# A change to a kernel

A Trainium2 kernel in raw Bass. Each change is traced through the code before it is run; then its result is given, and at the end why.

## The inputs

From the reference program:

~~~python
kernel_name = 'mk_gnn_preln_d1_gnn_r8_22fb17'
_drawn_inputs = setup_inputs
def setup_inputs(seed: int=0):
    np.random.seed(seed)
    _w = jnp.asarray
    def _rec_inputs():
        import jax
        import jax.numpy as jnp
        _gk = jax.random.key(seed)
        x = -0.000202 + 1 * jax.random.normal(jax.random.fold_in(_gk, 1), (12500, 128), jnp.float32)
        src = jax.random.randint(jax.random.fold_in(_gk, 2), (200000,), 0, 12500, jnp.int32)
        dst = jax.random.randint(jax.random.fold_in(_gk, 3), (200000,), 0, 12500, jnp.int32)
        _o = jnp.argsort(dst, stable=True)
        src = src[_o]
        dst = dst[_o]
        edge_attr_32 = 0.000196303 + 1.00016 * jax.random.normal(jax.random.fold_in(_gk, 11), (200000, 32), jnp.float32)
        return (x, src, dst, edge_attr_32)
    x, src, dst, edge_attr_32 = _rec_inputs()
    def _L0_gnn_setup():
        import jax, jax.numpy as jnp
        import numpy as np
        N, E = (6250, 100000)
        D_IN, HID, H, C, E_DIM = (128, 128, 4, 32, 32)
        key = jax.random.key(seed)
        ks = jax.random.split(key, 16)
        def lin(k, fan_in, fan_out):
            return jax.random.normal(k, (fan_in, fan_out), jnp.float32) / np.sqrt(fan_in)
        return {'x': jax.random.normal(ks[0], (N, D_IN), jnp.float32), 'edge_index': jax.random.randint(ks[1], (2, E), 0, N, jnp.int32), 'edge_attr': jax.random.normal(ks[2], (E, E_DIM), jnp.float32), 'Wq': lin(ks[3], D_IN, HID), 'bq': jnp.zeros((HID,), jnp.float32), 'Wk': lin(ks[4], D_IN, HID), 'bk': jnp.zeros((HID,), jnp.float32), 'Wv': lin(ks[5], D_IN, HID), 'bv': jnp.zeros((HID,), jnp.float32), 'We': lin(ks[6], E_DIM, HID), 'Wskip': lin(ks[7], D_IN, HID), 'bskip': jnp.zeros((HID,), jnp.float32), 'W1': lin(ks[8], HID, HID), 'b1': jnp.zeros((HID,), jnp.float32), 'W2': lin(ks[9], HID, HID), 'b2': jnp.zeros((HID,), jnp.float32)}
    _L0_gnn_all = _L0_gnn_setup()
    _L0_gnn_in = {k: v for k, v in _L0_gnn_all.items() if k in ('Wq', 'bq', 'Wk', 'bk', 'Wv', 'bv', 'We', 'Wskip', 'bskip', 'W1', 'b1', 'W2', 'b2')}
    del _L0_gnn_all
    return {'x': x, 'src': src, 'dst': dst, 'edge_attr_32': edge_attr_32, 'L0_gnn_Wq': _L0_gnn_in['Wq'], 'L0_gnn_bq': _L0_gnn_in['bq'], 'L0_gnn_Wk': _L0_gnn_in['Wk'], 'L0_gnn_bk': _L0_gnn_in['bk'], 'L0_gnn_Wv': _L0_gnn_in['Wv'], 'L0_gnn_bv': _L0_gnn_in['bv'], 'L0_gnn_We': _L0_gnn_in['We'], 'L0_gnn_Wskip': _L0_gnn_in['Wskip'], 'L0_gnn_bskip': _L0_gnn_in['bskip'], 'L0_gnn_W1': _L0_gnn_in['W1'], 'L0_gnn_b1': _L0_gnn_in['b1'], 'L0_gnn_W2': _L0_gnn_in['W2'], 'L0_gnn_b2': _L0_gnn_in['b2']}
def setup_inputs(seed=0):
    import zlib
    import numpy as np
    out = dict(_drawn_inputs(seed))
    spreads = {'L0_gnn_bq': (0.0, 0.275),
     'L0_gnn_bk': (0.0, 0.8),
     'L0_gnn_bv': (0.0, 0.1),
     'L0_gnn_bskip': (0.0, 0.1),
     'L0_gnn_b1': (0.0, 0.1),
     'L0_gnn_b2': (0.0, 0.1)}
    factors = {}
    for name, (base, spread) in spreads.items():
        noise = np.random.default_rng([zlib.crc32(name.encode()), seed]).standard_normal(out[name].shape)
        drawn = base * np.exp(spread * noise) if base else spread * noise
        out[name] = jnp.asarray(drawn.astype(out[name].dtype))
    for name, factor in factors.items():
        out[name] = (out[name] * factor).astype(out[name].dtype)
    return out
~~~

## The kernel

This version passes the check below. Parts that the changes do not touch are left out, as marked.

~~~python
from contextlib import ExitStack
import concourse.bass as bass
from concourse import mybir
F32 = mybir.dt.float32
I32 = mybir.dt.int32
ALU = mybir.AluOpType
ACT = mybir.ActivationFunctionType
AX = mybir.AxisListType
EngineType = mybir.EngineType
P = 128
N, E, D, H, A = 12500, 200000, 128, 4, 32
C = D // H
CW = C + 1
NB = -(-N // P)
NT = -(-E // P)
GI = 4
BI = 32
GB = BI // GI
NBATCH = -(-(NT + NB - 1) // BI)
NI = NBATCH * BI
NC = NI // P
NG = NI // GI
SLOTS = 4
RING = 2 * GB
LAG = GB + GB // 2
PAD = 1 << 14
BIG = 1.0e30
SCALE = float(C) ** -0.5
EPS_LN, EPS_SUM = 1e-5, 1e-16
TAIL0 = (NBATCH - 4) * BI - NB
NTAIL = NI - (NBATCH - 4) * BI + NB
CB = 7
NCH = NB // CB
def wait(engine, semaphore, value):
    if not isinstance(value, int) or value > 0:
        engine.wait_ge(semaphore, value)
def wait_apart(engine, reached, *waits):
    for semaphore, value in waits:
        if not isinstance(value, int):
            engine.to_reg(value)
    engine.wait_ge(reached, 1)
    for semaphore, value in waits:
        wait(engine, semaphore, value)
def live(group):
    return not isinstance(group, int) or 0 <= group < NG
def index_and_nodes(nc, x, src, dst, attr, wq, bq, wk, bk, wv, bv, wskip, bskip, dram, qt, acc, ident, brow):
    kv_dram, skip_dram, dst_dram, src_dram, tag_dram, pen_dram, cp_dram, erec_dram, brow_dram, tail_dram = dram
    NQ = 4 * D
    FULL = (NT // P) * P
    REST = E // P - FULL
    LAST = E - (FULL + REST) * P
    with ExitStack() as ctx:
        def sb(name, shape, dt=F32):
            return ctx.enter_context(nc.sbuf_tensor(name, shape, dt))
        def sem(name):
            return ctx.enter_context(nc.semaphore(name))
        flat, used = acc[:].rearrange("p b f -> p (b f)"), [0]
        def part(shape):
            at, size = used[0], shape[0] * shape[1]
            used[0] += size
            return flat[:, at:at + size].rearrange("p (a b) -> p a b", a=shape[0])
        xs = sb("xs", [P, 2, CB, D])
        w4 = sb("w4", [P, NQ])
        bias4 = sb("bias4", [P, NQ])
        stats = sb("stats", [P, 2, CB, 6])
# ... lines 66 to 76 stand in the diff
        si_i = sb("si_i", [P, NC, P], I32)
        di = part([NC, P])
        si = part([NC, P])
        ndl = sb("ndl", [P, NC, P])
        tag = part([NC, P])
        tagp = part([NC, P])
        tagn = part([NC, P])
        lastd = sb("lastd", [P, NC])
        kint = sb("kint", [P, NB], I32)
        kf = sb("kf", [P, NB])
        k128 = sb("k128", [P, NB])
        iint = sb("iint", [P, NC], I32)
        ifl = sb("ifl", [P, NC])
        cmp1 = part([NB, NC])
        cmp2 = part([NC, NB])
        cnt = sb("cnt", [P, NB])
        start = sb("start", [P, NB])
        ones = sb("ones", [P, P])
        bsum = sb("bsum", [P, NC])
        bf = sb("bf", [P, NC])
        b128 = sb("b128", [P, NC])
        tf = sb("tf", [P, NC])
        ti = sb("ti", [P, NC], I32)
        cp = sb("cp", [P, 2, NC])
        cpx = sb("cpx", [NC, 2, 4, H, CW])
        bti = sb("bti", [NC, P], I32)
        cap = sb("cap", [1, 1])
        erec = sb("erec", [P, NC, 4, 2 * BI], I32)
        with ExitStack() as pctx:
            def pb(name, shape):
                return pctx.enter_context(nc.psum_tensor(name, shape, F32))
# ... lines 108 to 113 stand in the diff
            d_in, s_in = sem("d_in"), sem("s_in")
            scratch_out = sem("scratch_out")
            di_in, si_in = sem("di_in"), sem("si_in")
# ... lines 117 to 228 stand in the diff
                done = [0]
                def link(ins):
                    done[0] += 1
                    ins.then_inc(chain, 1)
                    dve.wait_ge(chain, done[0])
                V.memset(eps[:], EPS_LN)
                dve.wait_ge(iotas, 2)
                V.tensor_copy(kf[:], kint[:])
                link(V.tensor_copy(ifl[:], iint[:]))
                dve.wait_ge(d_in, 48)
                V.tensor_copy(lastd[:], dt_i[:, :, P - 1])
                link(V.tensor_scalar(k128[:], kf[:], float(P), None, ALU.mult))
# ... lines 241 to 333 stand in the diff
                V.tensor_copy(bti[:], p_i[0:NC, 0:P]).then_inc(small_sb, 1)
                dve.wait_ge(caps, 2)
                for d in range(2):
                    dve.wait_ge(small_ps, 2 + d)
# ... lines 338 to 367 stand in the diff
                pe.wait_ge(consts, 3)
# ... lines 369 to 400 stand in the diff
    TURNS = NG // UNR
    PENS = H + 1
    STEPS_LEFT = LAG + 1
    with ExitStack() as ctx:
        def sb(name, shape, dt=F32):
            return ctx.enter_context(nc.sbuf_tensor(name, shape, dt))
        def pb(name, shape):
            return ctx.enter_context(nc.psum_tensor(name, shape, F32))
        def sem(name):
            return ctx.enter_context(nc.semaphore(name))
        val = sb("val", [P, RING, GI, H, CW])
# ... lines 412 to 414 left out
        at = sb("at", [P, P])
        st = sb("st", [P, GI, P])
        we4 = sb("we4", [P, GI, D])
        wv = sb("wv", [P, 2, GI, H * CW])
        alpha = sb("alpha", [P, 2, H, BI])
        ex = sb("ex", [P, 2, H, BI])
        erec = sb("erec2", [P, 2, 2 * BI], I32)
# ... lines 422 to 435 left out
        p_e = pb("p_e", [P, 512])
        p_qd = pb("p_qd", [P, 512])
        p_st = pb("p_st", [P, 512])
        p_ag = [pb(f"p_ag{i}", [P, 512]) for i in range(2)]
        p_at = pb("p_at", [P, 512])
        p_al = pb("p_al", [P, 512])
        p_sm = pb("p_sm", [P, 512])
        p_row, p_col, p_m, p_f = p_sm[0:1, 0:P], p_sm[:, P:P + 1], p_sm[0:1, 132:132 + H], p_sm[:, 140:140 + H]
        p_ex = p_al[:, 256:256 + P]
        kv_in = [sem(f"kv_in{i}") for i in range(SLOTS)]
# ... lines 446 to 452 stand in the diff
        al_ps, last_f, row_f, carry_f, z_f, run_f, col_f, cin_f, fwd_done = (
            sem(n) for n in ("al_ps", "last_f", "row_f", "carry_f", "z_f", "run_f", "col_f", "cin_f", "fwd_done"))
        first_b, row_b, z_b, run_b, col_b, cin_b, max_done = (
            sem(n) for n in ("first_b", "row_b", "z_b", "run_b", "col_b", "cin_b", "max_done"))
        diff_done, ext_done, ex_ps, ex_done, m_ps, dm_sub, dm_done, f_ps, f_done = (
            sem(n) for n in ("diff_done", "ext_done", "ex_ps", "ex_done", "m_ps", "dm_sub", "dm_done", "f_ps", "f_done"))
        block = ctx.enter_context(nc.Block())
        def blocks_of(engine, n):
            return nc.values_load_multi_w_load_instructions(
                brow[0:1, bass.ds(GI * n, GI)], engines=[engine], min_val=0, max_val=NB - 1,
# ... lines 463 to 467 left out
        def _(sp):
# ... lines 469 to 481 left out
            def step(turn, s, table, tile0):
# ... lines 483 to 486 left out
                blocks = blocks_of(EngineType.SP, n)
# ... lines 488 to 505 left out
        @block.gpsimd
        def _(pool):
            nc.gpsimd.memset(we4[:], 0.0).then_inc(setup, 1)
            nc.gpsimd.iota(iota_i, pattern=[[1, P]], base=0, channel_multiplier=0).then_inc(setup, 1)
            nc.gpsimd.memset(sel4[:], 0.0).then_inc(setup, 1)
            nc.gpsimd.memset(one[:], 1.0).then_inc(setup, 1)
            nc.gpsimd.memset(zb[:], -BIG).then_inc(setup, 1)
            nc.gpsimd.memset(rf[:], -BIG).then_inc(setup, 1)
            pool.wait_ge(setup, 6)
            nc.gpsimd.tensor_copy(iota_f[:], iota_i).then_inc(setup, 1)
# ... lines 516 to 522 stand in the diff
                batch = ((erec_in[jj], 16 * (turn + 1)),) if s % GB == 0 else ()
                wait_apart(pool, setup, (alpha_done, n - SLOTS + 1), *batch)
                for i in range(GI):
                    t = GI * (s % GB) + i
                    nc.gpsimd.indirect_dma_start(
                        out=kvr[:, s % SLOTS, i, :], out_offset=None, in_=kv_dram,
                        in_offset=bass.IndirectOffsetOnAxis(ap=erec[:, jj, t:t + 1], axis=0)).then_inc(kv_in[s % SLOTS], 16)
            for s in range(UNR):
                step(0, s)
            with pool.Fori(1, TURNS) as turn:
# ... lines 533 to 535 left out
        def _(dve):
            V = nc.vector
            def add_item(turn, s, i, blocks):
# ... lines 539 to 541 left out
                rows = acc[:, bass.ds(blocks[i], 1), :]
# ... lines 543 to 547 left out
                rows = rows.rearrange("p a f -> p (a f)")
                V.tensor_tensor(rows, rows, p_ag[i // 2][:, (i % 2) * 256:(i % 2) * 256 + H * CW], ALU.add).then_inc(acc_done, 1)
            def rescale(turn, s, blocks):
# ... lines 551 to 555 left out
                rows = acc[:, bass.ds(blocks[0], 1), :].rearrange("p a (h c) -> p (a h) c", c=CW)
# ... lines 557 to 610 left out
            def step(turn, s):
# ... lines 612 to 617 left out
                blocks = blocks_of(EngineType.DVE, n - LAG - 1) if live(n - LAG - 1) else None
# ... lines 619 to 648 left out
                if late:
                    add_item(turn, s, 1, blocks)
                softmax(turn, s, 1)
                add_item(turn, s, 3 - late, blocks)
                if here:
                    dve.wait_ge(prod_done, n + 1)
                    if s % GB == 0:
                        wait(dve, al_ps, j - 1)
                    t0 = GI * (s % GB)
                    V.tensor_reduce(alpha[:, jj, :, t0:t0 + GI].rearrange("e h i -> e i h"),
                                    kpart.rearrange("e i (h c) -> e i h c", h=H), axis=AX.X, op=ALU.add).then_inc(alpha_done, 1)
# ... lines 660 to 666 stand in the diff
                for s in range(UNR):
                    step(turn, s)
            for s in range(STEPS_LEFT):
                step(TURNS, s)
        @block.scalar
        def _(act):
            S = nc.scalar
            def one_hots(turn, s):
                n = UNR * turn + s
                if not live(n):
# ... lines 677 to 681 left out
                for i in range(GI):
                    t = BI + GI * (s % GB) + i
                    last = S.activation(onehot[:, slot, i, :], iota_f[:], ACT.Square, bias=erec[:, jj, t:t + 1].bitcast(F32))
# ... lines 685 to 697 left out
            def step(turn, s):
# ... lines 699 to 804 left out
            def step(turn, s):
                softmax(turn, s, 0)
                transposes(turn, s + 1)
                edge_terms(turn, s + 1)
                softmax(turn, s, 1)
                queries(turn, s + 1)
                sums(turn, s - LAG)
                softmax(turn, s, 2)
# ... lines 813 to 826 left out
def output(nc, x, w1, b1, w2, b2, out, dram, acc, ident):
    skip_dram = dram[1]
    WID = 4
    WHOLE = NB // WID
    REST = NB - WHOLE * WID
    BUFS = 4
    TURNS = WHOLE // BUFS
    with ExitStack() as ctx:
        def sb(name, shape, dt=F32):
            return ctx.enter_context(nc.sbuf_tensor(name, shape, dt))
        def sem(name):
            return ctx.enter_context(nc.semaphore(name))
        xs = sb("x3", [P, BUFS, WID, D])
# ... lines 840 to 870 left out
        r0, r1 = WHOLE * WID * P, (NB - 1) * P
# ... lines 872 to 907 left out
            def step(turn, s):
                g = BUFS * turn + s
                w = width(g)
                pool.wait_ge(out_ready, g + 1)
                pool.wait_ge(x_loaded[s], 16 * (turn + 1) + 16 * (w < WID))
                wait(pool, out_stored[s], 16 * turn)
                nc.gpsimd.tensor_tensor(res[:, s, 0:w, :], o[:, s, 0:w, :], xs[:, s, 0:w, :], ALU.add).then_inc(xo_ready, 1)
# ... lines 915 to 952 left out
            def step(turn, s):
                g = BUFS * turn + s
                m = width(g) * P
                act.wait_ge(h1_ps, g + 1)
                S.activation(h1[:, 0:m], p_1[:, 0:m], ACT.Gelu_apprx_tanh, bias=b1s[:, 0:1]).then_inc(h1_sb, 1)
                transposed(g + 1)
                act.wait_ge(h2_ps, g + 1)
                wait(act, y_ps, g)
                S.activation(h2[:, 0:m], p_2[:, 0:m], ACT.Gelu_apprx_tanh, bias=b2s[:, 0:1]).then_inc(h2_sb, 1)
# ... lines 962 to 981 left out
            def step(turn, s):
                g = BUFS * turn + s
                m = width(g) * P
                if m:
                    pe.wait_ge(ot_sb, g + 1)
                    wait(pe, h1_sb, g)
                    T.matmul(p_1[:, 0:m], w1s[:], ot[:, 0:m], start=True, stop=True).then_inc(h1_ps, 1)
                transposes_out(g - 1)
                transposes_in(g + 1, (s + 1) % BUFS)
                if m:
                    pe.wait_ge(h1_sb, g + 1)
                    wait(pe, h2_sb, g)
                    T.matmul(p_2[:, 0:m], w2s[:], h1[:, 0:m], start=True, stop=True).then_inc(h2_ps, 1)
# ... lines 995 to 1006 left out
        acc = ctx.enter_context(nc.sbuf_tensor("acc", [P, NB, H * CW], F32))
        ident = ctx.enter_context(nc.sbuf_tensor("ident", [P, P], F32))
        with ExitStack() as inner:
            qt = inner.enter_context(nc.sbuf_tensor("qt", [P, NB, D], F32))
            brow = inner.enter_context(nc.sbuf_tensor("brow", [1, NI], I32))
# ... lines 1012 to 1035 left out
~~~

## The check

Each version is built for the chip and then run in the instruction-level simulator with its race detector on. The run must end, and the outputs must be finite and agree with the reference within bounds. A version can fail by a data race, a semaphore race, a deadlock, NaN or inf, wrong values, a read of memory that it has not written, or a refusal by the build. The simulator fills memory that was never written with NaN and refuses most reads of bytes that still belong to an earlier tile.

## Change 1, to the kernel above

~~~diff
--- before.py
+++ after.py
@@ -66,11 +66,11 @@
         mv = sb("mv", [P, 2, CB, 2])
         std = sb("std", [P, 2, CB])
         rstd = sb("rstd", [P, 2, CB])
+        shift = sb("shift", [P, 2, CB])
         eps = sb("eps", [P, 1])
         xn = sb("xn", [P, 2, D])
         ht = sb("ht", [P, 2, P])
-        kvs = sb("kvs", [P, 2, CB, 2 * D])
-        sks = sb("sks", [P, 2, CB, D])
+        nodes = sb("nodes", [P, 2, CB, 3 * D])
         dt_i = sb("dt_i", [P, NC, P], I32)
         st_i = sb("st_i", [P, NC, P], I32)
         di_i = sb("di_i", [P, NC, P], I32)
@@ -108,6 +108,7 @@
             p_t = [pb(f"p_t{i}", [P, 512]) for i in range(2)]
             p_q = [pb(f"p_q{i}", [P, NQ]) for i in range(2)]
             p_i = pb("p_i", [P, 512])
+            p_tr = [pb(f"p_tr{i}", [P, 512]) for i in range(2)]
             x_in = [sem(f"x_in{i}") for i in range(2)]
             w_in = sem("w_in")
             stored = [sem(f"stored{i}") for i in range(2)]
@@ -117,112 +118,133 @@
             tag_out, tagp_in, pen_out, idx_out, brow_out, brow_in, tail_out = (
                 sem(n) for n in ("tag_out", "tagp_in", "pen_out", "idx_out", "brow_out", "brow_in", "tail_out"))
             pads, consts, iotas, caps = sem("pads"), sem("consts"), sem("iotas"), sem("caps")
-            chain = sem("index_chain")
-            cnt_ready, count_ps, ti_ready, tag_ready, pen_ready, tagn_pen, cp_ready = (
-                sem(n) for n in ("cnt_ready", "count_ps", "ti_ready", "tag_ready", "pen_ready", "tagn_pen", "cp_ready"))
-            si_f, tr_ps, tr_sb, small_ps, small_sb = (sem(n) for n in ("si_f", "tr_ps", "tr_sb", "small_ps", "small_sb"))
-            stats_done, aggr_done, std_done, rstd_done = (sem(n) for n in ("stats_done", "aggr_done", "std_done", "rstd_done"))
+            chain, table_chain = sem("index_chain"), sem("table_chain")
+            cnt_ready, count_ps, ti_ready, pen_ready, cp_ready = (
+                sem(n) for n in ("cnt_ready", "count_ps", "ti_ready", "pen_ready", "cp_ready"))
+            tables_f, tr_ps, tr_sb, small_ps, small_sb = (sem(n) for n in ("tables_f", "tr_ps", "tr_sb", "small_ps", "small_sb"))
+            stats_done, aggr_done, std_done, rstd_done, shift_done = (
+                sem(n) for n in ("stats_done", "aggr_done", "std_done", "rstd_done", "shift_done"))
             xn_ready, xt_ps, ht_ready, qkvs_ps, qkvs_out = (sem(n) for n in ("xn_ready", "xt_ps", "ht_ready", "qkvs_ps", "qkvs_out"))
             block = pctx.enter_context(nc.Block())
+            PAIRS = NCH // 2
+            MID = 4
+            FIRST = 3
+            TR = -(-NC // 4)
             @block.sync
             def _(sp):
-                sp.dma_start(dt_i[:, 0:NC - 1, :], dst[0:FULL * P].rearrange("(c p e) -> p c e", p=P, e=P)).then_inc(d_in, 16)
-                sp.dma_start(st_i[:, 0:NC - 1, :], src[0:FULL * P].rearrange("(c p e) -> p c e", p=P, e=P)).then_inc(s_in, 16)
-                for i, w in enumerate((wk, wv, wq, wskip)):
-                    sp.dma_start(w4[:, i * D:(i + 1) * D], w).then_inc(w_in, 16)
-                for i, b in enumerate((bk, bv, bq, bskip)):
-                    sp.dma_start(bias4[:, i * D:(i + 1) * D],
-                                 b.rearrange("(a c) -> a c", a=1).broadcast_to([P, D])).then_inc(w_in, 16)
                 def load_x(c, ch):
-                    wait(sp, xn_ready, (c - 1) * CB)
-                    sp.dma_start(xs[:, ch, :, :], x[bass.ds(c * (CB * P), CB * P), :].rearrange("(u p) d -> p u d", p=P)
-                                 ).then_inc(x_in[ch], 16)
+                    for lo, hi in ((0, FIRST), (FIRST, CB)):
+                        wait(sp, xn_ready, (c - 2) * CB + hi)
+                        if isinstance(c, int) and c == NCH - 1 and hi == CB:
+                            hi = CB - 1
+                            sp.dma_start(xs[0:N - r1, ch, hi, :], x[r1:N, :]).then_inc(x_in[ch], 16)
+                        sp.dma_start(xs[:, ch, lo:hi, :], x[bass.ds((c * CB + lo) * P, (hi - lo) * P), :].rearrange("(u p) d -> p u d", p=P)
+                                     ).then_inc(x_in[ch], 16)
                 def store_nodes(c, ch):
                     sp.wait_ge(qkvs_out, (c + 1) * CB)
                     rows = bass.ds(c * (CB * P), CB * P)
-                    sp.dma_start(kv_dram[rows, :].rearrange("(u p) d -> p u d", p=P), kvs[:, ch, :, :]).then_inc(stored[ch], 16)
-                    sp.dma_start(skip_dram[rows, :].rearrange("(u p) d -> p u d", p=P), sks[:, ch, :, :]).then_inc(stored[ch], 16)
-                load_x(0, 0)
-                load_x(1, 1)
+                    sp.dma_start(kv_dram[rows, :].rearrange("(u p) d -> p u d", p=P), nodes[:, ch, :, 0:2 * D]).then_inc(stored[ch], 16)
+                    sp.dma_start(skip_dram[rows, :].rearrange("(u p) d -> p u d", p=P), nodes[:, ch, :, 2 * D:3 * D]).then_inc(stored[ch], 16)
+                r0, r1 = (NB - CB) * P, (NB - 1) * P
+                sp.dma_start(dt_i[:, 0:NC - 1, :], dst[0:FULL * P].rearrange("(c p e) -> p c e", p=P, e=P)).then_inc(d_in, 16)
                 sp.wait_ge(pads, 1)
                 sp.dma_start(dt_i[0:REST, NC - 1, :], dst[FULL * P:(FULL + REST) * P].rearrange("(p e) -> p e", e=P)).then_inc(d_in, 16)
                 sp.dma_start(dt_i[REST:REST + 1, NC - 1, 0:LAST], dst[(FULL + REST) * P:E].rearrange("(p e) -> p e", p=1)).then_inc(d_in, 16)
+                load_x(0, 0)
+                for i, w in enumerate((wk, wv, wskip, wq)):
+                    sp.dma_start(w4[:, i * D:(i + 1) * D], w).then_inc(w_in, 16)
+                for i, b in enumerate((bk, bv, bskip, bq)):
+                    sp.dma_start(bias4[:, i * D:(i + 1) * D],
+                                 b.rearrange("(a c) -> a c", a=1).broadcast_to([P, D])).then_inc(w_in, 16)
+                sp.dma_start(st_i[:, 0:NC - 1, :], src[0:FULL * P].rearrange("(c p e) -> p c e", p=P, e=P)).then_inc(s_in, 16)
                 sp.wait_ge(pads, 2)
                 sp.dma_start(st_i[0:REST, NC - 1, :], src[FULL * P:(FULL + REST) * P].rearrange("(p e) -> p e", e=P)).then_inc(s_in, 16)
                 sp.dma_start(st_i[REST:REST + 1, NC - 1, 0:LAST], src[(FULL + REST) * P:E].rearrange("(p e) -> p e", p=1)).then_inc(s_in, 16)
                 sp.wait_ge(d_in, 48)
                 sp.dma_start(dst_dram.rearrange("(c p) e -> p c e", p=P), dt_i[:]).then_inc(scratch_out, 16)
+                load_x(1, 1)
                 sp.wait_ge(s_in, 48)
                 sp.dma_start(src_dram.rearrange("(c p) e -> p c e", p=P), st_i[:]).then_inc(scratch_out, 16)
-                rows = E - TAIL0 * P
-                sp.dma_start(tail_dram[0:rows, :], attr[TAIL0 * P:E, :]).then_inc(tail_out, 16)
-                sp.dma_start(tail_dram[rows:NTAIL * P, :], attr[0:NTAIL * P - rows, :]).then_inc(tail_out, 16)
-                with sp.Fori(0, NCH // 2 - 2) as it:
+                with sp.Fori(0, PAIRS - 2) as it:
                     for ch in range(2):
                         load_x(2 * it + 2 + ch, ch)
                         store_nodes(2 * it + ch, ch)
-                load_x(NCH - 2, 0)
-                store_nodes(NCH - 4, 0)
-                r0, r1 = (NB - CB) * P, (NB - 1) * P
-                sp.wait_ge(xn_ready, (NCH - 2) * CB)
-                sp.dma_start(xs[:, 1, 0:CB - 1, :], x[r0:r1, :].rearrange("(u p) d -> p u d", p=P)).then_inc(x_in[1], 16)
-                sp.dma_start(xs[0:N - r1, 1, CB - 1, :], x[r1:N, :]).then_inc(x_in[1], 16)
-                store_nodes(NCH - 3, 1)
+                for c in range(NCH - 4, NCH - 2):
+                    load_x(c + 2, c % 2)
+                    store_nodes(c, c % 2)
                 store_nodes(NCH - 2, 0)
                 sp.wait_ge(qkvs_out, NB)
-                for dram_t, s in ((kv_dram, kvs), (skip_dram, sks)):
-                    sp.dma_start(dram_t[r0:r1, :].rearrange("(u p) d -> p u d", p=P), s[:, 1, 0:CB - 1, :]).then_inc(stored[1], 16)
-                    sp.dma_start(dram_t[r1:N, :], s[0:N - r1, 1, CB - 1, :]).then_inc(stored[1], 16)
-                sp.wait_ge(tag_ready, 1)
-                sp.wait_ge(caps, 1)
-                sp.dma_start(tag_dram[1:1 + NI * P].rearrange("(c p e) -> p c e", p=P, e=P), tag).then_inc(tag_out, 16)
-                sp.dma_start(tag_dram[0:1].rearrange("(a e) -> a e", a=1), cap[0:1, 0:1]).then_inc(tag_out, 16)
-                sp.dma_start(tag_dram[1 + NI * P:2 + NI * P].rearrange("(a e) -> a e", a=1), cap[0:1, 0:1]).then_inc(tag_out, 16)
-                sp.wait_ge(tag_out, 48)
-                sp.dma_start(tagp, tag_dram[0:NI * P].rearrange("(c p e) -> p c e", p=P, e=P)).then_inc(tagp_in, 16)
-                sp.dma_start(tagn, tag_dram[2:2 + NI * P].rearrange("(c p e) -> p c e", p=P, e=P)).then_inc(tagp_in, 16)
-                sp.wait_ge(pen_ready, 1)
-                sp.dma_start(pen_dram[:, 0:P].rearrange("(c p) e -> p c e", p=P), tagp).then_inc(pen_out, 16)
-                sp.wait_ge(tagn_pen, 1)
-                sp.dma_start(pen_dram[:, P:P + 1].rearrange("(c p) e -> p c e", p=P), tagn[:, :, P - 1:P],
-                             allow_slow_non_contiguous=True).then_inc(pen_out, 16)
-                sp.wait_ge(small_sb, 1)
-                sp.dma_start(brow_dram.rearrange("(c i) -> c i", c=NC), bti[:]).then_inc(brow_out, 16)
-                sp.wait_ge(brow_out, 16)
-                sp.dma_start(brow[:], brow_dram.rearrange("(a i) -> a i", a=1)).then_inc(brow_in, 16)
-                sp.wait_ge(small_sb, 3)
-                for d in range(2):
-                    sp.dma_start(cp_dram[:, d, :].rearrange("(c q) f -> c q f", q=4),
-                                 cpx[:, d, :, :, :].rearrange("c q h t -> c q (h t)")).then_inc(idx_out, 16)
-                sp.wait_ge(tr_sb, 2 * NC)
-                sp.dma_start(erec_dram.rearrange("j e f -> e j f"), erec[:].rearrange("e c q f -> e (c q) f")).then_inc(idx_out, 16)
-                sp.wait_ge(idx_out, 48)
-                sp.wait_ge(pen_out, 32)
-                sp.wait_ge(brow_in, 16)
-                sp.wait_ge(tail_out, 32)
-                sp.wait_ge(stored[0], 32 * (NCH // 2))
-                sp.wait_ge(stored[1], 32 * (NCH // 2 - 1) + 64)
+                for table, f0, f1 in ((kv_dram, 0, 2 * D), (skip_dram, 2 * D, 3 * D)):
+                    sp.dma_start(table[r0:r1, :].rearrange("(u p) d -> p u d", p=P), nodes[:, 1, 0:CB - 1, f0:f1]).then_inc(stored[1], 16)
+                    sp.dma_start(table[r1:N, :], nodes[0:N - r1, 1, CB - 1, f0:f1]).then_inc(stored[1], 16)
+                sp.wait_ge(stored[0], 32 * PAIRS)
+                sp.wait_ge(stored[1], 32 * (PAIRS - 1) + 64)
             @block.gpsimd
             def _(pool):
-                nc.gpsimd.memset(dt_i[:, NC - 1, :], PAD).then_inc(pads, 1)
-                nc.gpsimd.memset(st_i[:, NC - 1, :], 0).then_inc(pads, 1)
-                nc.gpsimd.memset(ones[:], 1.0).then_inc(consts, 1)
-                nc.gpsimd.memset(ident[:], 0.0).then_inc(consts, 1)
+                G = nc.gpsimd
+                G.memset(dt_i[:, NC - 1, :], PAD).then_inc(pads, 1)
+                G.memset(st_i[:, NC - 1, :], 0).then_inc(pads, 1)
+                G.memset(ones[:], 1.0).then_inc(consts, 1)
+                G.memset(ident[:], 0.0).then_inc(consts, 1)
                 pool.wait_ge(consts, 2)
-                nc.gpsimd.affine_select(out=ident[:], in_=ident[:], compare_op=ALU.not_equal, fill=1.0, base=0,
-                                        pattern=[[-1, P]], channel_multiplier=1).then_inc(consts, 1)
-                nc.gpsimd.iota(kint[:], pattern=[[1, NB]], base=0, channel_multiplier=0).then_inc(iotas, 1)
-                nc.gpsimd.iota(iint[:], pattern=[[P, NC]], base=0, channel_multiplier=1).then_inc(iotas, 1)
-                nc.gpsimd.memset(cap[:, 0:1], -1.0).then_inc(caps, 1)
-                nc.gpsimd.memset(cpx[:], -BIG).then_inc(caps, 1)
+                G.affine_select(out=ident[:], in_=ident[:], compare_op=ALU.not_equal, fill=1.0, base=0,
+                                pattern=[[-1, P]], channel_multiplier=1).then_inc(consts, 1)
+                G.iota(kint[:], pattern=[[1, NB]], base=0, channel_multiplier=0).then_inc(iotas, 1)
+                G.iota(iint[:], pattern=[[P, NC]], base=0, channel_multiplier=1).then_inc(iotas, 1)
+                G.memset(cap[:, 0:1], -1.0).then_inc(caps, 1)
+                G.memset(cpx[:], -BIG).then_inc(caps, 1)
+                rows = E - TAIL0 * P
+                pool.dma_start(tail_dram[0:rows, :], attr[TAIL0 * P:E, :]).then_inc(tail_out, 16)
+                pool.dma_start(tail_dram[rows:NTAIL * P, :], attr[0:NTAIL * P - rows, :]).then_inc(tail_out, 16)
                 pool.wait_ge(ti_ready, 1)
                 pool.wait_ge(scratch_out, 32)
                 for c in range(NC):
                     at = bass.IndirectOffsetOnAxis(ap=ti[:, c:c + 1], axis=0)
-                    nc.gpsimd.indirect_dma_start(out=di_i[:, c, :], out_offset=None, in_=dst_dram, in_offset=at).then_inc(di_in, 16)
+                    G.indirect_dma_start(out=di_i[:, c, :], out_offset=None, in_=dst_dram, in_offset=at).then_inc(di_in, 16)
                 for c in range(NC):
                     at = bass.IndirectOffsetOnAxis(ap=ti[:, c:c + 1], axis=0)
-                    nc.gpsimd.indirect_dma_start(out=si_i[:, c, :], out_offset=None, in_=src_dram, in_offset=at).then_inc(si_in, 16)
+                    G.indirect_dma_start(out=si_i[:, c, :], out_offset=None, in_=src_dram, in_offset=at).then_inc(si_in, 16)
+                pool.wait_ge(di_in, 16 * NC)
+                G.tensor_copy(di, di_i[:]).then_inc(table_chain, 1)
+                pool.wait_ge(table_chain, 1)
+                G.tensor_scalar(tag, di, float(P), None, ALU.mult).then_inc(table_chain, 1)
+                pool.wait_ge(table_chain, 2)
+                G.tensor_tensor(tag, tag, bf[:].unsqueeze(2).broadcast_to([P, NC, P]), ALU.add).then_inc(table_chain, 1)
+                pool.wait_ge(table_chain, 3)
+                pool.wait_ge(caps, 1)
+                pool.dma_start(tag_dram[1:1 + NI * P].rearrange("(c p e) -> p c e", p=P, e=P), tag).then_inc(tag_out, 16)
+                pool.dma_start(tag_dram[0:1].rearrange("(a e) -> a e", a=1), cap[0:1, 0:1]).then_inc(tag_out, 16)
+                pool.dma_start(tag_dram[1 + NI * P:2 + NI * P].rearrange("(a e) -> a e", a=1), cap[0:1, 0:1]).then_inc(tag_out, 16)
+                G.tensor_tensor(ndl[:], b128[:].unsqueeze(2).broadcast_to([P, NC, P]), di, ALU.subtract).then_inc(tables_f, 1)
+                pool.wait_ge(tag_out, 48)
+                pool.dma_start(tagp, tag_dram[0:NI * P].rearrange("(c p e) -> p c e", p=P, e=P)).then_inc(tagp_in, 16)
+                pool.dma_start(tagn, tag_dram[2:2 + NI * P].rearrange("(c p e) -> p c e", p=P, e=P)).then_inc(tagp_in, 16)
+                pool.wait_ge(si_in, 16 * NC)
+                G.tensor_copy(si, si_i[:]).then_inc(tables_f, 1)
+                pool.wait_ge(tagp_in, 32)
+                G.tensor_tensor(tagp, tag, tagp, ALU.not_equal).then_inc(table_chain, 1)
+                G.tensor_tensor(tagn, tag, tagn, ALU.not_equal).then_inc(table_chain, 1)
+                pool.wait_ge(table_chain, 4)
+                G.tensor_scalar(tagp, tagp, -BIG, None, ALU.mult).then_inc(pen_ready, 1)
+                pool.wait_ge(table_chain, 5)
+                G.tensor_scalar(tagn, tagn, -BIG, None, ALU.mult).then_inc(pen_ready, 1)
+                pool.wait_ge(pen_ready, 2)
+                pool.dma_start(pen_dram[:, 0:P].rearrange("(c p) e -> p c e", p=P), tagp).then_inc(pen_out, 16)
+                pool.dma_start(pen_dram[:, P:P + 1].rearrange("(c p) e -> p c e", p=P), tagn[:, :, P - 1:P],
+                               allow_slow_non_contiguous=True).then_inc(pen_out, 16)
+                pool.wait_ge(tr_sb, 2 * TR)
+                pool.dma_start(erec_dram.rearrange("j e f -> e j f"), erec[:].rearrange("e c q f -> e (c q) f")).then_inc(idx_out, 16)
+                pool.wait_ge(small_sb, 3)
+                pool.dma_start(brow_dram.rearrange("(c i) -> c i", c=NC), bti[:]).then_inc(brow_out, 16)
+                for d in range(2):
+                    pool.dma_start(cp_dram[:, d, :].rearrange("(c q) f -> c q f", q=4),
+                                   cpx[:, d, :, :, :].rearrange("c q h t -> c q (h t)")).then_inc(idx_out, 16)
+                pool.wait_ge(brow_out, 16)
+                pool.dma_start(brow[:], brow_dram.rearrange("(a i) -> a i", a=1)).then_inc(brow_in, 16)
+                pool.wait_ge(idx_out, 48)
+                pool.wait_ge(pen_out, 32)
+                pool.wait_ge(brow_in, 16)
+                pool.wait_ge(tail_out, 32)
             @block.vector
             def _(dve):
                 V = nc.vector
@@ -241,93 +263,70 @@
                 link(V.tensor_tensor(cmp1, lastd[:].unsqueeze(1).broadcast_to([P, NB, NC]),
                                      k128[:].unsqueeze(2).broadcast_to([P, NB, NC]), ALU.is_lt))
                 V.tensor_reduce(cnt[:], cmp1, axis=AX.X, op=ALU.add).then_inc(cnt_ready, 1)
+                dve.wait_ge(x_in[0], 32)
+                for u in range(CB):
+                    V.bn_stats(stats[:, 0, u, :], xs[:, 0, u, :]).then_inc(stats_done, 1)
+                for u in range(CB):
+                    dve.wait_ge(stats_done, u + 1)
+                    V.bn_aggr(mv[:, 0, u, :], stats[:, 0, u, :]).then_inc(aggr_done, 1)
                 dve.wait_ge(count_ps, 1)
                 link(V.tensor_tensor(start[:], p_i[:, 0:NB], kf[:], ALU.add))
-                link(V.tensor_tensor(cmp2, start[:].unsqueeze(1).broadcast_to([P, NC, NB]),
-                                     ifl[:].unsqueeze(2).broadcast_to([P, NC, NB]), ALU.is_le))
+                V.tensor_tensor(cmp2, start[:].unsqueeze(1).broadcast_to([P, NC, NB]),
+                                ifl[:].unsqueeze(2).broadcast_to([P, NC, NB]), ALU.is_le).then_inc(chain, 1)
+                done[0] += 1
+                def inverse(c, ch):
+                    dve.wait_ge(std_done, c + 1)
+                    V.reciprocal(rstd[:, ch, :], std[:, ch, :]).then_inc(rstd_done, 1)
+                def shifts(c, ch):
+                    dve.wait_ge(rstd_done, c + 1)
+                    V.scalar_tensor_tensor(shift[:, ch, :], mv[:, ch, :, 0], -1.0, rstd[:, ch, :], ALU.mult, ALU.mult).then_inc(shift_done, 1)
+                inverse(0, 0)
+                shifts(0, 0)
+                dve.wait_ge(chain, done[0])
                 link(V.tensor_reduce(bsum[:], cmp2, axis=AX.X, op=ALU.add))
                 link(V.tensor_scalar(bf[:], bsum[:], -1.0, None, ALU.add))
                 link(V.tensor_tensor(tf[:], ifl[:], bf[:], ALU.subtract))
                 V.tensor_scalar(b128[:], bf[:], float(P), None, ALU.mult)
                 V.tensor_copy(ti[:], tf[:]).then_inc(ti_ready, 1)
-                def add_bias(it, k):
-                    n = 2 * CB * it + k
-                    ch, v = k // CB, k % CB
-                    if v == 0:
-                        wait(dve, stored[ch], 32 * it)
+                dve.wait_ge(w_in, 128)
+                def step(turn, k):
+                    n = 2 * CB * turn + k
+                    ch, u = k // CB, k % CB
+                    c, nx = 2 * turn + ch, 1 - ch
+                    more = not isinstance(c, int) or c + 1 < NCH
+                    shares = ((0, 2), (2, 4), (4, CB))
+                    if more and 1 <= u <= 3:
+                        lo, hi = shares[u - 1]
+                        wait_apart(dve, w_in, (stats_done, (c + 1) * CB + hi))
+                        for v in range(lo, hi):
+                            V.bn_aggr(mv[:, nx, v, :], stats[:, nx, v, :]).then_inc(aggr_done, 1)
+                    if more and u < 3:
+                        lo, hi = shares[u]
+                        full = 32 * (turn + 1 + ch)
+                        if u == 0:
+                            dve.wait_ge(x_in[nx], full - 16)
+                        elif u == 1:
+                            dve.wait_ge(x_in[nx], full + (16 if isinstance(c, int) and c + 2 == NCH else 0))
+                        for v in range(lo, hi):
+                            V.bn_stats(stats[:, nx, v, :], xs[:, nx, v, :]).then_inc(stats_done, 1)
+                    if more and u == 4:
+                        inverse(c + 1, nx)
+                    if u == 0:
+                        wait(dve, stored[ch], 32 * turn)
                     dve.wait_ge(qkvs_ps, n + 1)
                     pq = p_q[k % 2]
-                    V.tensor_tensor(kvs[:, ch, v, :], pq[:, 0:2 * D], bias4[:, 0:2 * D], ALU.add)
-                    V.tensor_tensor(qt[:, bass.ds(n, 1), :].rearrange("p a d -> p (a d)"), pq[:, 2 * D:3 * D], bias4[:, 2 * D:3 * D], ALU.add)
-                    V.tensor_tensor(sks[:, ch, v, :], pq[:, 3 * D:NQ], bias4[:, 3 * D:NQ], ALU.add).then_inc(qkvs_out, 1)
-                def chunk(it, ch, more, last=False):
-                    c = 2 * it + ch
-                    nx = 1 - ch
-                    for u in range(CB):
-                        n = c * CB + u
-                        k = ch * CB + u
-                        wait(dve, xt_ps, n - 1)
-                        if u == 0:
-                            dve.wait_ge(rstd_done, c + 1)
-                        V.tensor_scalar(xn[:, k % 2, :], xs[:, ch, u, :],
-                                        mv[:, ch, u, 0:1], rstd[:, ch, u:u + 1], ALU.subtract, ALU.mult).then_inc(xn_ready, 1)
-                        if more:
-                            if u == 0:
-                                dve.wait_ge(x_in[nx], 16 * (it + 1 + ch) + 16 * (last and ch == 0))
-                            V.bn_stats(stats[:, nx, u, :], xs[:, nx, u, :]).then_inc(stats_done, 1)
-                        if k >= 2:
-                            add_bias(it, k - 2)
-                        elif not isinstance(it, int) or it > 0:
-                            add_bias(it - 1, k - 2 + 2 * CB)
-                        if more:
-                            wait_apart(dve, w_in, (stats_done, (c + 1) * CB + u + 1))
-                            V.bn_aggr(mv[:, nx, u, :], stats[:, nx, u, :]).then_inc(aggr_done, 1)
-                    if more:
-                        dve.wait_ge(std_done, c + 2)
-                        V.reciprocal(rstd[:, nx, :], std[:, nx, :]).then_inc(rstd_done, 1)
-                dve.wait_ge(x_in[0], 16)
-                for u in range(CB):
-                    V.bn_stats(stats[:, 0, u, :], xs[:, 0, u, :]).then_inc(stats_done, 1)
-                for u in range(CB):
-                    dve.wait_ge(stats_done, u + 1)
-                    V.bn_aggr(mv[:, 0, u, :], stats[:, 0, u, :]).then_inc(aggr_done, 1)
-                dve.wait_ge(std_done, 1)
-                V.reciprocal(rstd[:, 0, :], std[:, 0, :]).then_inc(rstd_done, 1)
-                dve.wait_ge(w_in, 128)
-                chunk(0, 0, True)
-                chunk(0, 1, True)
-                with dve.Fori(1, NCH // 2 - 1) as it:
-                    chunk(it, 0, True)
-                    chunk(it, 1, True)
-                chunk(NCH // 2 - 1, 0, True, last=True)
-                chunk(NCH // 2 - 1, 1, False)
-                add_bias(NCH // 2 - 1, 2 * CB - 2)
-                add_bias(NCH // 2 - 1, 2 * CB - 1)
-                dve.wait_ge(di_in, 16 * NC)
-                link(V.tensor_copy(di, di_i[:]))
-                bcast = b128[:].unsqueeze(2).broadcast_to([P, NC, P])
-                V.tensor_scalar(tag, di, float(P), None, ALU.mult).then_inc(chain, 1)
-                done[0] += 1
-                V.tensor_tensor(ndl[:], bcast, di, ALU.subtract)
-                dve.wait_ge(chain, done[0])
-                V.tensor_tensor(tag, tag, bf[:].unsqueeze(2).broadcast_to([P, NC, P]), ALU.add).then_inc(tag_ready, 1)
-                dve.wait_ge(si_in, 16 * NC)
-                V.tensor_copy(si, si_i[:]).then_inc(si_f, 1)
-                for n in range(2 * NC):
-                    c, which = n // 2, n % 2
-                    dve.wait_ge(tr_ps, n + 1)
-                    pv = p_t[which][:, 0:P].rearrange("e (q t) -> e q t", q=4)
-                    if which == 0:
-                        V.tensor_copy(erec[:, c, :, 0:BI], pv).then_inc(tr_sb, 1)
-                    else:
-                        V.tensor_copy(erec[:, c, :, BI:2 * BI].bitcast(F32), pv).then_inc(tr_sb, 1)
-                dve.wait_ge(tagp_in, 32)
-                link(V.tensor_tensor(tagp, tag, tagp, ALU.not_equal))
-                link(V.tensor_tensor(tagn, tag, tagn, ALU.not_equal))
-                V.tensor_scalar(tagp, tagp, -BIG, None, ALU.mult).then_inc(pen_ready, 1)
-                V.tensor_scalar(tagn, tagn, -BIG, None, ALU.mult).then_inc(tagn_pen, 1)
-                dve.wait_ge(tagn_pen, 1)
-                dve.wait_ge(pen_ready, 1)
+                    V.tensor_tensor(nodes[:, ch, u, :], pq[:, 0:3 * D], bias4[:, 0:3 * D], ALU.add)
+                    V.tensor_tensor(qt[:, bass.ds(n, 1), :].rearrange("p a d -> p (a d)"), pq[:, 3 * D:NQ], bias4[:, 3 * D:NQ], ALU.add
+                                    ).then_inc(qkvs_out, 1)
+                    if more and u == 4:
+                        shifts(c + 1, nx)
+                def pair(turn):
+                    for k in range(2 * CB):
+                        step(turn, k)
+                pair(0)
+                with dve.Fori(1, MID) as turn:
+                    pair(turn)
+                dve.wait_ge(pen_ready, 2)
                 V.tensor_reduce(cp[:, 0, :], tagp, axis=AX.X, op=ALU.add).then_inc(cp_ready, 1)
                 V.tensor_reduce(cp[:, 1, :], tagn, axis=AX.X, op=ALU.add).then_inc(cp_ready, 1)
                 dve.wait_ge(small_ps, 1)
@@ -338,30 +337,55 @@
                     V.tensor_copy(cpx[:, d, :, :, (1 - d):(1 - d) + BI],
                                   p_i[0:NC, P * (1 + d):P * (2 + d)].rearrange("c (q t) -> c q t", q=4).unsqueeze(2)
                                   .broadcast_to([NC, 4, H, BI])).then_inc(small_sb, 1)
+                with dve.Fori(MID, PAIRS - 1) as turn:
+                    pair(turn)
+                pair(PAIRS - 1)
             @block.scalar
             def _(act):
                 S = nc.scalar
                 def chunk_std(c, ch):
                     act.wait_ge(aggr_done, (c + 1) * CB)
                     S.activation(std[:, ch, :], mv[:, ch, :, 1], ACT.Sqrt, bias=eps[:, 0:1]).then_inc(std_done, 1)
-                def blocks(c, ch):
-                    for u in range(CB):
-                        n = c * CB + u
-                        k = (ch * CB + u)
-                        act.wait_ge(xt_ps, n + 1)
-                        wait(act, qkvs_ps, n - 1)
-                        S.activation(ht[:, k % 2, :], p_t[k % 2][:, 0:P], ACT.Relu).then_inc(ht_ready, 1)
+                def normalise(turn, k):
+                    n = 2 * CB * turn + k
+                    ch, u = (k // CB) % 2, k % CB
+                    if isinstance(n, int) and n >= NB:
+                        return
+                    if u == 0:
+                        act.wait_ge(shift_done, 2 * turn + k // CB + 1)
+                    wait(act, xt_ps, n - 1)
+                    S.activation(xn[:, k % 2, :], xs[:, ch, u, :], ACT.Identity, scale=rstd[:, ch, u:u + 1],
+                                 bias=shift[:, ch, u:u + 1]).then_inc(xn_ready, 1)
+                def relu(turn, k):
+                    n = 2 * CB * turn + k
+                    if isinstance(n, int) and n >= NB:
+                        return
+                    act.wait_ge(xt_ps, n + 1)
+                    wait(act, qkvs_ps, n - 1)
+                    S.activation(ht[:, k % 2, :], p_t[k % 2][:, 0:P], ACT.Relu).then_inc(ht_ready, 1)
+                def pair(turn):
+                    for k in range(2 * CB):
+                        relu(turn, k + 1)
+                        normalise(turn, k + 2)
+                        if k % CB == 3 and not (isinstance(turn, int) and 2 * turn + k // CB + 1 >= NCH):
+                            chunk_std(2 * turn + k // CB + 1, 1 - k // CB)
                 chunk_std(0, 0)
-                for ch in range(2):
-                    blocks(ch, ch)
-                    chunk_std(ch + 1, 1 - ch)
-                with act.Fori(1, NCH // 2 - 1) as it:
-                    for ch in range(2):
-                        blocks(2 * it + ch, ch)
-                        chunk_std(2 * it + ch + 1, 1 - ch)
-                blocks(NCH - 2, 0)
-                chunk_std(NCH - 1, 1)
-                blocks(NCH - 1, 1)
+                normalise(0, 0)
+                normalise(0, 1)
+                relu(0, 0)
+                pair(0)
+                with act.Fori(1, MID) as turn:
+                    pair(turn)
+                for which in range(2):
+                    for m in range(TR):
+                        w = min(4, NC - 4 * m)
+                        act.wait_ge(tr_ps, which * TR + m + 1)
+                        pv = p_tr[(which * TR + m) % 2][:, 0:w * P].rearrange("e (c q t) -> e c q t", c=w, q=4)
+                        to = erec[:, 4 * m:4 * m + w, :, which * BI:(which + 1) * BI]
+                        S.activation(to.bitcast(F32) if which else to, pv, ACT.Copy).then_inc(tr_sb, 1)
+                with act.Fori(MID, PAIRS - 1) as turn:
+                    pair(turn)
+                pair(PAIRS - 1)
             @block.tensor
             def _(pe):
                 T = nc.tensor
@@ -369,32 +393,42 @@
                 pe.wait_ge(cnt_ready, 1)
                 T.matmul(p_i[:, 0:NB], ones[:], cnt[:], start=True, stop=True).then_inc(count_ps, 1)
                 pe.wait_ge(w_in, 128)
-                def transpose(n, k):
+                def transpose(turn, k):
+                    n = 2 * CB * turn + k
+                    if isinstance(n, int) and n >= NB:
+                        return
                     pe.wait_ge(xn_ready, n + 1)
                     wait(pe, ht_ready, n - 1)
                     T.transpose(p_t[k % 2][:, 0:P], xn[:, k % 2, :], ident[:]).then_inc(xt_ps, 1)
-                def product(n, k):
+                def product(turn, k):
+                    n = 2 * CB * turn + k
                     pe.wait_ge(ht_ready, n + 1)
                     wait(pe, qkvs_out, n - 1)
                     T.matmul(p_q[k % 2][:], ht[:, k % 2, :], w4[:], start=True, stop=True).then_inc(qkvs_ps, 1)
-                def pair(it):
+                def pair(turn):
                     for k in range(2 * CB):
-                        transpose(2 * CB * it + k, k)
-                        if k >= 1:
-                            product(2 * CB * it + k - 1, k - 1)
-                    product(2 * CB * it + 2 * CB - 1, 2 * CB - 1)
+                        transpose(turn, k + 1)
+                        product(turn, k)
+                transpose(0, 0)
                 pair(0)
-                with pe.Fori(1, NCH // 2) as it:
-                    pair(it)
-                pe.wait_ge(si_f, 1)
-                for n in range(2 * NC):
-                    wait(pe, tr_sb, n - 1)
-                    T.transpose(p_t[n % 2][:, 0:P], (si if n % 2 == 0 else ndl)[:, n // 2, :], ident[:]).then_inc(tr_ps, 1)
+                with pe.Fori(1, MID) as turn:
+                    pair(turn)
+                pe.wait_ge(tables_f, 2)
+                for which, table in ((0, si), (1, ndl[:])):
+                    for m in range(TR):
+                        bank = which * TR + m
+                        wait(pe, tr_sb, bank - 1)
+                        for i in range(min(4, NC - 4 * m)):
+                            last = T.transpose(p_tr[bank % 2][:, i * P:(i + 1) * P], table[:, 4 * m + i, :], ident[:])
+                        last.then_inc(tr_ps, 1)
                 T.transpose(p_i[0:NC, 0:P], bf[:], ident[:]).then_inc(small_ps, 1)
                 pe.wait_ge(cp_ready, 2)
                 for d in range(2):
                     pe.wait_ge(small_sb, 1 + d)
                     T.transpose(p_i[0:NC, P * (1 + d):P * (2 + d)], cp[:, d, :], ident[:]).then_inc(small_ps, 1)
+                with pe.Fori(MID, PAIRS - 1) as turn:
+                    pair(turn)
+                pair(PAIRS - 1)
 def edges(nc, attr, we, dram, qt, acc, ident, brow):
     kv_dram, skip_dram, dst_dram, src_dram, tag_dram, pen_dram, cp_dram, erec_dram, brow_dram, tail_dram = dram
     UNR = 2 * GB
@@ -446,7 +480,7 @@
         attr_in = [sem(f"attr_in{i}") for i in range(SLOTS)]
         erec_in = [sem(f"erec_in{i}") for i in range(2)]
         pen_in = [sem(f"pen_in{i}") for i in range(2)]
-        we_in, setup = sem("we_in"), sem("setup")
+        we_in, setup, cleared = sem("we_in"), sem("setup"), sem("cleared")
         at_ps, at_sb, st_ps, st_sb, sq_done, onehot_done = (sem(n) for n in ("at_ps", "at_sb", "st_ps", "st_sb", "sq_done", "onehot_done"))
         e_ps, q_ps, k_done, v_done, prod_done, alpha_done = (sem(n) for n in ("e_ps", "q_ps", "k_done", "v_done", "prod_done", "alpha_done"))
         wv_done, agg_ps, acc_done, scaled = (sem(n) for n in ("wv_done", "agg_ps", "acc_done", "scaled"))
@@ -516,7 +550,6 @@
             nc.gpsimd.affine_select(out=sel4[:], in_=sel4[:], compare_op=ALU.not_equal, fill=1.0, base=0,
                                     pattern=[[-BI, H]], channel_multiplier=1).then_inc(setup, 1)
             nc.gpsimd.memset(val[:, :, :, :, C:CW], 1.0).then_inc(setup, 1)
-            nc.gpsimd.memset(acc[:], 0.0).then_inc(setup, 1)
             def step(turn, s):
                 n = UNR * turn + s
                 jj = s // GB
@@ -660,7 +693,9 @@
                 if late:
                     add_item(turn, s, 3, blocks)
                 softmax(turn, s, 2)
-            dve.wait_ge(setup, 10)
+            V.memset(acc[:], 0.0).then_inc(cleared, 1)
+            dve.wait_ge(cleared, 1)
+            dve.wait_ge(setup, 9)
             for s in range(UNR):
                 step(0, s)
             with dve.Fori(1, TURNS) as turn:
~~~

### Trace

1. The hunks, in diff order.
- Buffers: `shift` is added, and `nodes` [P,2,7,384] replaces `kvs` and `sks`.
- PSUM: `p_tr`, two banks.
- Semaphores: `table_chain`, `tables_f` and `shift_done` come in; `tag_ready`, `tagn_pen` and `si_f` go.
- SP: each x chunk is loaded by two DMAs (tiles 0-2, then 3-6) on `x_in[ch]`; the weight order changes; index stores leave SP.
- Pool: takes the tail copies, the table arithmetic (`di`, `tag`, `ndl`, `si`, `tagp`, `tagn`) and its DMAs.
- DVE: statistics in three shares, `inverse`/`shifts`, one 3D-wide bias add, index work between turns 3 and 4.
- ACT: normalises and evacuates `p_tr`.
- PE: look-ahead transposes, table transposes four to a bank.
- Edges: the `acc` memset moves to DVE with `cleared`; the `setup` wait falls from 10 to 9.

2. Constants: NB=98, NI=1664, NC=13, NCH=14, PAIRS=7, TR=4. The listed PSUM tensors take 2+2+1+2=7 banks of 8. `nodes` has exactly the bytes of `kvs` plus `sks`, and `shift` adds 56 bytes a partition. The parts inside `acc` sum to 5·1664+2·1274=10868 floats of 12936. Space closes.

3. Weight order. `(wk, wv, wskip, wq)` gives columns k, v, skip, q. `nodes` takes 0:3D and `qt` takes 3D:NQ. The stores take 0:2D for kv and 2D:3D for skip. Biases follow the same order. Consistent.

4. x loads: SP side. Chunk c waits `xn_ready >= (c-2)*7+3`, then `+7`. For c=0 and c=1 the values are -11, -7 and -4, 0, all skipped by `wait`. For c=2 they are 3 and 7, so tiles 0-2 of the slot are normalised before being overwritten. At c=13 tiles 3-5 and the 84-row tile 6 are two DMAs, three in all. Slot reuse is safe.

5. x loads: DVE side, counted. Step (turn 0, k=0) has ch=0, nx=1 and full=32, so it executes `dve.wait_ge(x_in[nx], full - 16)`, which is `x_in[1] >= 16`, then `bn_stats` on tiles 0 and 1 of slot 1. At k=1 it waits 32. In a middle trip, c=7 (turn 3, ch=1), full=160 on `x_in[0]`, so the waits are 144 and 160. At c=12, full=224 on `x_in[1]`; six earlier chunks gave 192, so the waits are 208 and then 240 with the extra 16. The totals agree with the increments.

6. Can `x_in[1] >= 16` be met by anything other than the first DMA of chunk 1? `load_x(1, 1)` issues both DMAs back to back, each with `.then_inc(x_in[ch], 16)`, with no wait between them. The Trainium skill's DMA page says each DMA adds to its semaphore as its up to 16 engines finish independently, that completion is not FIFO per issuing engine, and that two DMAs in flight sharing one semaphore can fill a count before the earlier has landed. Eight increments from tiles 0-2 and eight from tiles 3-6 make 16 while tiles 0-1 are incomplete.

7. Is some other wait standing between them? The DVE's last x wait is `x_in[0] >= 32`, on the other semaphore, and `w_in >= 128` covers the weights. Neither orders chunk 1. SP issues the second DMA without waiting for the first's completion. In later chunks the second is gated by `xn_ready`, which says nothing about the first DMA's completion. The suspicion stands: the intermediate wait can be met by a mixture of two DMAs' increments. The initial chunk's wait of 32 and the later waits for the whole chunk are sound; only `full - 16` is not.

8. Normalise pipeline. `shift = mean * -1 * rstd`, and Identity with scale `rstd` and bias `shift` gives (x-mean)*rstd. ACT waits `shift_done >= c+1` at u=0. `shift[nx]` is rewritten at u=4 of chunk c; the previous step's `qkvs_ps >= 7c+4` implies normalisation through 7c+3, so chunk c-1's readers are done. `xn`, `ht`, `p_t` and `p_q` each keep a two-slot wait at n-1. `nodes` waits `stored[ch] >= 32*turn`, a full count.

9. Cycle check around u=3 to 5. ACT at k=3 does relu(4), normalise(5), then `chunk_std` waiting for the aggregates issued at DVE step u=3. DVE gets there after product 2, already available. At k=5 normalise(7) waits for `shifts` after product(4), which needs transpose(5) and relu(4), both already fed by ACT. No cycle. At n=98 `normalise`, `relu` and `transpose` return.

10. The middle insertion. After turn 3, ACT has relu through 56 and PE has transpose through 56; chunk 8's shift was produced in chunk 7. PE waits `tables_f >= 2` (Pool), ACT waits `tr_ps`, DVE waits `pen_ready >= 2` (Pool). Pool up to there depends only on early DVE values and SP's scratch writes. `tr_sb` ends at 8=2·TR, and PE's `bank - 1` wait protects `p_tr`. `small_sb` runs 1, 2, 3. No deadlock.

11. Pool tables. Each dependent instruction has a wait: `table_chain` 1, 2, 3, then 4 and 5 for `tagp` and `tagn`. `tag_out >= 48`, `tagp_in >= 32` and `idx_out >= 48` are complete sums. `b128` precedes `ti`, whose increment is waited for, on the FIFO DVE. All Pool operands are SBUF. ACT reads `p_tr` from PSUM, which it may.

12. Edges. The visible Pool increments of `setup` are six, the iota copy, the affine select and the `val` memset: nine. DVE clears `acc` and waits `cleared` before use. Waits on `setup` in the omitted lines cannot be checked.

13. Weighing. Arithmetic, slots and cycles close; the one fault is the partial-count wait on `x_in`. It is met at the first pair step, with two same-semaphore DMAs unordered between themselves. The stale read is schedule-dependent, but the ambiguity of the wait is in the program on every schedule, so a race detector should name it as a semaphore race before values matter. The remaining chance of passing is that it treats one queue's increments as ordered.

Verdict before the run: it fails with a semaphore race (chance of passing: 17 in 100).

### Result

The version was refused by the build.

~~~text
AssertionError: tensor_tensor on nc.gpsimd: not_equal with in0 dt.float32, in1 dt.float32 and out dt.float32 has no Pool-engine datapath: with a floating-point out the Pool engine runs only pow, or add, subtract and mult on floating-point inputs (neuron-cc: NCC_IBIR766 "the Pool engine only supports pow/add/subtract/mult for float TensorTensor", or NCC_IXCG966 / NCC_IXCG083 when in0 is a 32- or 64-bit integer); use nc.vector.tensor_tensor
  line 1067, in kernel: graph_transformer(nc, *args)
  line 1047, in graph_transformer: index_and_nodes(nc, x, src, dst, attr, wq, bq, wk, bk, wv, bv, wskip, bskip, dram, qt, acc, ident, brow)
  line 182, in index_and_nodes: @block.gpsimd
  line 225, in _: G.tensor_tensor(tagp, tag, tagp, ALU.not_equal).then_inc(table_chain, 1)
~~~

## Trying a fix

The build refuses `G.tensor_tensor(tagp, tag, tagp, ALU.not_equal)`: all three operands are float32, and for a floating-point output Pool's `tensor_tensor` offers only `pow`, or `add`, `subtract` and `mult`. Change 1 set this off by moving the table arithmetic from DVE to Pool. The `tagn` line repeats the slip. Pool's earlier copies, product, sum and difference were accepted, so only the two compares are moved back to DVE. It can run them after turn 3, behind `tagp_in`, and feed `table_chain` counts 4 and 5 to the Pool products. No step of the trace found this. Separately, steps 6 and 7 hold: `x_in[nx]` at `full - 16` can be filled by both DMAs of a chunk, a fault the refusal hid. It needs one semaphore for each share, which keeps the early start on tiles 0-1.

~~~diff
--- before.py
+++ after.py
@@ -110,5 +110,5 @@
             p_i = pb("p_i", [P, 512])
             p_tr = [pb(f"p_tr{i}", [P, 512]) for i in range(2)]
-            x_in = [sem(f"x_in{i}") for i in range(2)]
+            x_in = [sem(f"x_in{i}") for i in range(4)]
             w_in = sem("w_in")
             stored = [sem(f"stored{i}") for i in range(2)]
@@ -138,7 +138,7 @@
                         if isinstance(c, int) and c == NCH - 1 and hi == CB:
                             hi = CB - 1
-                            sp.dma_start(xs[0:N - r1, ch, hi, :], x[r1:N, :]).then_inc(x_in[ch], 16)
+                            sp.dma_start(xs[0:N - r1, ch, hi, :], x[r1:N, :]).then_inc(x_in[2 + ch], 16)
                         sp.dma_start(xs[:, ch, lo:hi, :], x[bass.ds((c * CB + lo) * P, (hi - lo) * P), :].rearrange("(u p) d -> p u d", p=P)
-                                     ).then_inc(x_in[ch], 16)
+                                     ).then_inc(x_in[ch + (2 if lo else 0)], 16)
                 def store_nodes(c, ch):
                     sp.wait_ge(qkvs_out, (c + 1) * CB)
@@ -222,7 +222,4 @@
                 pool.wait_ge(si_in, 16 * NC)
                 G.tensor_copy(si, si_i[:]).then_inc(tables_f, 1)
-                pool.wait_ge(tagp_in, 32)
-                G.tensor_tensor(tagp, tag, tagp, ALU.not_equal).then_inc(table_chain, 1)
-                G.tensor_tensor(tagn, tag, tagn, ALU.not_equal).then_inc(table_chain, 1)
                 pool.wait_ge(table_chain, 4)
                 G.tensor_scalar(tagp, tagp, -BIG, None, ALU.mult).then_inc(pen_ready, 1)
@@ -264,5 +261,6 @@
                                      k128[:].unsqueeze(2).broadcast_to([P, NB, NC]), ALU.is_lt))
                 V.tensor_reduce(cnt[:], cmp1, axis=AX.X, op=ALU.add).then_inc(cnt_ready, 1)
-                dve.wait_ge(x_in[0], 32)
+                dve.wait_ge(x_in[0], 16)
+                dve.wait_ge(x_in[2], 16)
                 for u in range(CB):
                     V.bn_stats(stats[:, 0, u, :], xs[:, 0, u, :]).then_inc(stats_done, 1)
@@ -303,9 +301,9 @@
                     if more and u < 3:
                         lo, hi = shares[u]
-                        full = 32 * (turn + 1 + ch)
+                        full = 16 * (turn + 1 + ch)
                         if u == 0:
-                            dve.wait_ge(x_in[nx], full - 16)
+                            dve.wait_ge(x_in[nx], full)
                         elif u == 1:
-                            dve.wait_ge(x_in[nx], full + (16 if isinstance(c, int) and c + 2 == NCH else 0))
+                            dve.wait_ge(x_in[2 + nx], full + (16 if isinstance(c, int) and c + 2 == NCH else 0))
                         for v in range(lo, hi):
                             V.bn_stats(stats[:, nx, v, :], xs[:, nx, v, :]).then_inc(stats_done, 1)
@@ -327,4 +325,7 @@
                 with dve.Fori(1, MID) as turn:
                     pair(turn)
+                dve.wait_ge(tagp_in, 32)
+                V.tensor_tensor(tagp, tag, tagp, ALU.not_equal).then_inc(table_chain, 1)
+                V.tensor_tensor(tagn, tag, tagn, ALU.not_equal).then_inc(table_chain, 1)
                 dve.wait_ge(pen_ready, 2)
                 V.tensor_reduce(cp[:, 0, :], tagp, axis=AX.X, op=ALU.add).then_inc(cp_ready, 1)
~~~

DVE has a compare datapath, and `tagp_in >= 32` orders its reads after Pool's `tag` write. Pool then gets `table_chain` 4 and 5; nothing that DVE needs before the compares waits for them, so no cycle appears. Each x wait is now a full sum: chunk 13 ends at 112 on `x_in[1]` and 128 on `x_in[3]`. Two semaphores are added. The remaining risk is mostly in lines that were never built or run, and in the left-out waits on `setup`. Chance of passing: 70 in 100.

The patched version passed the check.

The pass confirms that the build accepts the float compares on DVE and that the order through `tagp_in` and `table_chain` holds; the patched version was not run on a chip. The patch cures the refusal but gives up two compares on Pool and their overlap with DVE's pairs up to turn 3. The split of `x_in` was never tested alone, so "a fault the refusal hid" rests on the argument of steps 6 and 7, not on a run. The tuple `shares` has three entries, so "one semaphore for each share" is inexact: the patch gives each slot one semaphore for each of its two load ranges, tiles 0-2 and tiles 3-6.

## Why change 1 failed

The deciding rule comes from the build's message: an operation must exist on the engine for the operands' dtypes. `tag`, `tagp` and `tagn` come from `part(...)`, views of `acc`, which is allocated as F32, so no operand of the compares is an integer. Before the change both compares stood on DVE as `V.tensor_tensor`, and that version passed.

On a chip. The build refuses this version, so no program exists and nothing reaches a chip.

The trace in hindsight. Step 11 fell short. It looked at the waits on `table_chain` and said of the operands only "All Pool operands are SBUF", so it checked memory but not whether the ALU operation exists on the engine. The compares were printed with their removed DVE counterparts. A move of a comparison to another engine called for that test.

Steps 5 to 7 named a shared-semaphore wait, `dve.wait_ge(x_in[nx], full - 16)`. The count is ambiguous by the rule that step 6 takes from the DMA page. No run shows it failing: the refusal came first, and the patched version already had a semaphore for each load range of a slot. Step 13 was wrong to call that wait "the one fault", so the verdict foresaw a failure but named a semaphore race where the build refused the version.

Steps 3 and 9 hold against the printed code; step 6's eight increments from each DMA are sound as an example.

To carry over. When a change moves an elementwise instruction from the Vector engine to the Pool engine, check the ALU operation with its input and output dtypes for that engine, not only the operands' memory; here a float `not_equal` was refused.
